# A change to a kernel

A Trainium2 kernel in Tile for eight cores. Each change is traced through the code before it is run; then its result is given, and at the end why.

## The inputs

From the reference program:

~~~python
kernel_name = 'mk_adaln_attn_ffn_d1_seqx_r4_553b1d'
~~~

The reference program's inputs, by name, type and shape, before any split over the cores:

~~~text
x: bfloat16 [8, 512, 256]
cond_1024: bfloat16 [8, 256]
L0_cond_Wx: bfloat16 [256, 256]
L0_cond_Wh: bfloat16 [256, 256]
L0_cond_b: bfloat16 [256]
L0_attn_A_log: bfloat16 [64]
L0_attn_D: bfloat16 [256]
L0_attn_C_re: bfloat16 [256, 64]
L0_attn_C_im: bfloat16 [256, 64]
L0_attn_log_dt: bfloat16 [256]
L0_cond2_W_f: bfloat16 [256, 256]
L0_cond2_b_f: bfloat16 [256]
L0_cond2_W_i: bfloat16 [256, 256]
L0_cond2_b_i: bfloat16 [256]
L0_cond2_W_h: bfloat16 [256, 256]
L0_cond2_b_h: bfloat16 [256]
L0_ffn_router_w: bfloat16 [256, 16]
L0_ffn_router_b: bfloat16 [16]
L0_ffn_w_gate: bfloat16 [16, 256, 352]
L0_ffn_w_up: bfloat16 [16, 256, 352]
L0_ffn_w_down: bfloat16 [16, 352, 256]
L0_ffn_sw_gate: bfloat16 [256, 352]
L0_ffn_sw_up: bfloat16 [256, 352]
L0_ffn_sw_down: bfloat16 [352, 256]
~~~

## The kernel

This version passes the check below.

~~~python
import ml_dtypes
import numpy as np
import concourse.bass as bass
import concourse.tile as tile
from concourse import mybir
from concourse.kernels.custom_comms.mesh import tile_mesh_allgather_device
F32, F16, BF = mybir.dt.float32, mybir.dt.float16, mybir.dt.bfloat16
U32, U16, I32 = mybir.dt.uint32, mybir.dt.uint16, mybir.dt.int32
AF = mybir.ActivationFunctionType
OP = mybir.AluOpType
AX = mybir.AxisListType
SYNC = mybir.DependencyInfo(mybir.DependencyClass.Sync, mybir.DependencyReason.DATA)
NOSYNC = mybir.DependencyInfo(mybir.DependencyClass.NoSync, mybir.DependencyReason.SCHED_ONLY)
GROUPS = [list(range(8))]
ALL = ("core_a", "core_b", "hbm")
WARM = 20
NSEG = 64
E = 16
NT = 23
CAP = 640.0
TOL = 2.0 ** -8
NFIX = 16
OOB = 2000.0
def input_shard_spec():
    return {
        "x": (ALL, None, None),
        "cond_1024": (ALL, None),
        "L0_attn_C_re": (ALL, None),
        "L0_attn_log_dt": (ALL,),
    }
def _tables():
    p = np.arange(128)
    base = 8 * (p % 64) + p // 64
    kk = np.arange(512)
    fwd = np.zeros((128, 4, 1024), np.float16)
    for g in range(4):
        t = base + 2 * g
        ang = np.pi * ((t[:, None] * (2 * kk[None, :] + 1)) % 2048) / 1024.0
        fwd[:, g, :512] = np.cos(ang)
        fwd[:, g, 512:] = np.sin(ang)
    l = np.arange(512)
    inv = np.zeros((128, 8, 512), np.float16)
    for q in range(4):
        k = 128 * q + p
        ang = np.pi * ((l[None, :] * (2 * k[:, None] + 1)) % 2048) / 1024.0
        inv[:, q, :] = np.cos(ang)
        inv[:, 4 + q, :] = np.sin(ang)
    return fwd, inv, base.astype(np.float32)
def kernel(tc, ins, outs):
    nc = tc.nc
    V, S, P, G, D = nc.vector, nc.scalar, nc.tensor, nc.gpsimd, nc.sync
    fwd_np, inv_np, base_np = _tables()
    fwd_d = nc.inline_tensor(fwd_np, name="dft_fwd")
    inv_d = nc.inline_tensor(inv_np, name="dft_inv")
    eyeb_d = nc.inline_tensor(np.eye(128).astype(ml_dtypes.bfloat16), name="eye_b")
    c_tri, c_base, c_row, c_iota, c_thr, c_tau, c_dst, c_g2 = 0, 128, 256, 384, 400, 404, 428, 432
    cst_np = np.zeros((128, 440), np.float32)
    cst_np[:, c_tri:c_tri + 128] = np.triu(np.ones((128, 128)), 1)
    cst_np[:, c_base:c_base + 128] = base_np
    cst_np[:, c_row:c_row + 128] = np.arange(128)
    cst_np[:, c_iota:c_iota + E] = np.arange(E)
    cst_np[:, c_thr:c_thr + 4] = 128 * np.arange(4)
    cst_np[:, c_tau:c_tau + NT] = np.arange(NT)
    cst_np[:, c_dst:c_dst + 4] = 8 * np.arange(128)[:, None] + 2 * np.arange(4)[None, :] + 1 - OOB
    cst_np[:, c_g2:c_g2 + 8] = (np.arange(2)[:, None] + 2 * np.arange(4)[None, :]).reshape(8)
    cst_d = nc.inline_tensor(cst_np, name="consts")
    lower = (np.arange(8)[None, :] < np.arange(8)[:, None]).astype(np.float32)
    mask_d = nc.inline_tensor(np.tile(lower, (1, 128)), name="lowmask")
    xin, out = ins["x"], outs[0]
    pid = nc.sync.partition_id()
    with tc.sbuf_pool(name="sb", bufs=1) as sb, tc.sbuf_pool(name="wk", bufs=2) as wk, \
            tc.psum_pool(name="ps", bufs=1) as ps:
        def pt(tag, shape=(128, 512), dt=F32, name=None):
            return ps.tile(list(shape), dt, tag=tag, bufs={"a": 2, "u": 4, "t": 2}[tag], name=name or "ps_" + tag)
        x_t = sb.tile([128, 4, 256], BF, name="x_t")
        D.dma_start(out=x_t[:], in_=xin[0].rearrange("(i p) d -> p i d", p=128))
        eyeb = sb.tile([128, 128], BF, name="eyeb")
        S.dma_start(out=eyeb[:], in_=eyeb_d[:, :])
        Wx = sb.tile([128, 2, 256], BF, name="Wx")
        D.dma_start(out=Wx[:], in_=ins["L0_cond_Wx"].rearrange("(k p) h -> p k h", p=128))
        Wh = sb.tile([128, 2, 256], BF, name="Wh")
        S.dma_start(out=Wh[:], in_=ins["L0_cond_Wh"].rearrange("(k p) h -> p k h", p=128))
        brow = sb.tile([128, 256], BF, name="brow")
        G.memset(brow[:], 0.0)
        row0 = sb.tile([2, 128], BF, name="row0")
        D.dma_start(out=row0[:], in_=ins["cond_1024"][0].rearrange("(k p) -> k p", p=128))
        G.dma_start(out=brow[0:1, :], in_=ins["L0_cond_b"].rearrange("(o d) -> o d", o=1))
        dtb = sb.tile([128, 16], BF, name="dtb")
        alb = sb.tile([128, 1], BF, name="alb")
        for h in range(2):
            D.dma_start(out=alb[64 * h:64 * h + 64, :], in_=ins["L0_attn_A_log"].rearrange("(n o) -> n o", o=1))
            D.dma_start(out=dtb[64 * h:64 * h + 64, :],
                        in_=ins["L0_attn_log_dt"][16 * h:16 * h + 16].rearrange("(o m) -> o m", o=1).to_broadcast([64, 16]))
        rows = sb.tile([8, 128], BF, name="rows")
        for i, n in enumerate(["L0_attn_D", "L0_cond2_b_f", "L0_cond2_b_i", "L0_cond2_b_h"]):
            G.dma_start(out=rows[2 * i:2 * i + 2, :], in_=ins[n].rearrange("(k p) -> k p", p=128))
        cst = sb.tile([128, 440], F32, name="cst")
        D.dma_start(out=cst[:], in_=cst_d[:, :])
        C16 = sb.tile([16, 2, 64], BF, name="C16")
        G.dma_start(out=C16[:], in_=ins["L0_attn_C_re"].rearrange("(h m) n -> m h n", h=2))
        fwd = sb.tile([128, 4, 1024], F16, name="fwd")
        D.dma_start(out=fwd[:], in_=fwd_d[:, :, :])
        gw_n = {}
        for n in ("W_f", "W_i", "W_h"):
            gw_n[n] = sb.tile([128, 2, 256], BF, name="n" + n)
            D.dma_start(out=gw_n[n][:], in_=ins["L0_cond2_" + n].rearrange("(k p) d -> p k d", p=128))
        inv = sb.tile([128, 8, 512], F16, name="inv", tag="inv")
        D.dma_start(out=inv[:], in_=inv_d[:, :, :])
        lmask = sb.tile([128, 8], F32, name="lmask")
        D.dma_start(out=lmask[:], in_=mask_d[bass.ds(pid, 1), :].rearrange("o (p r) -> (o p) r", p=128))
        rw = sb.tile([128, 2, E], BF, name="rw")
        D.dma_start(out=rw[:], in_=ins["L0_ffn_router_w"].rearrange("(k p) e -> p k e", p=128))
        rbp = sb.tile([128, E], BF, name="rbp")
        G.memset(rbp[:], 0.0)
        D.dma_start(out=rbp[0:1, :], in_=ins["L0_ffn_router_b"].rearrange("(o e) -> o e", o=1))
        wg = sb.tile([128, E + 1, 2, 352], BF, name="wg")
        wu = sb.tile([128, E + 1, 2, 352], BF, name="wu")
        wd = sb.tile([128, E + 1, 3, 256], BF, name="wd")
        G.memset(wd[96:128, :, 2, :], 0.0)
        for (t, n) in ((wg, "gate"), (wu, "up")):
            D.dma_start(out=t[:, E, :, :], in_=ins["L0_ffn_sw_" + n].rearrange("(k p) f -> p k f", p=128))
        D.dma_start(out=wd[:, E, 0:2, :], in_=ins["L0_ffn_sw_down"][0:256].rearrange("(k p) f -> p k f", p=128))
        D.dma_start(out=wd[0:96, E, 2, :], in_=ins["L0_ffn_sw_down"][256:352])
        for e in range(E):
            D.dma_start(out=wg[:, e, :, :], in_=ins["L0_ffn_w_gate"][e].rearrange("(k p) f -> p k f", p=128))
            D.dma_start(out=wu[:, e, :, :], in_=ins["L0_ffn_w_up"][e].rearrange("(k p) f -> p k f", p=128))
            D.dma_start(out=wd[:, e, 0:2, :], in_=ins["L0_ffn_w_down"][e, 0:256].rearrange("(k p) f -> p k f", p=128))
            if e % 4 == 3:
                D.dma_start(out=wd[0:96, e - 3:e + 1, 2, :], in_=ins["L0_ffn_w_down"][e - 3:e + 1, 256:352].rearrange("e p f -> p e f"))
        ones_s = sb.tile([128, 128], BF, name="ones_s")
        V.memset(ones_s[:], 1.0)
        ones4 = sb.tile([128, 256], BF, name="ones4")
        G.memset(ones4[:], 1.0)
        zero = sb.tile([128, 512], F32, name="zero")
        G.memset(zero[:], 0.0)
        epsb = sb.tile([128, 1], F32, name="epsb")
        V.memset(epsb[:], 1e-8)
        xP = sb.tile([128, 2, 8, NSEG + 3], BF, name="xP")
        V.memset(xP[:, :, :, 0:3], 0.0)
        xT = xP[:, :, :, 3:]
        for h in range(2):
            px = pt("a", (128, 512), BF, "px")
            for i in range(4):
                P.transpose(px[:, 128 * i:128 * i + 128], x_t[:, i, 128 * h:128 * h + 128], eyeb[:])
            dst, src = xT[:, h].rearrange("p s k -> p k s"), px[:].rearrange("p (k s) -> p k s", s=8)
            if h:
                S.activation(out=dst, in_=src, func=AF.Copy)
            else:
                V.tensor_copy(out=dst, in_=src)
        h0v = sb.tile([128, 2], F32, name="h0v")
        vec = sb.tile([128, 8], F32, name="vec")
        Dv, bfv, biv, bhv = (vec[:, 2 * i:2 * i + 2] for i in range(4))
        eyeh = sb.tile([128, 128], F16, name="eyeh")
        V.tensor_copy(out=eyeh[:], in_=eyeb[:])
        hA = [sb.tile([128, 2, 2, 32], F16, name=f"hs{i}") for i in range(2)]
        uT = sb.tile([128, 2, 8, NSEG], F16, name="uT")
        latest = {}
        def seq(engine, inst):
            if engine in latest:
                tc.add_manual_dep(inst.ins, latest[engine].ins.name, NOSYNC, reason="in the order written")
            latest[engine] = inst
            return inst
        def mm(*args, **kw):
            return seq("PE", P.matmul(*args, skip_group_check=True, **kw))
        def turn_pe(*args):
            return seq("PE", P.transpose(*args))
        def act(**kw):
            return seq("ACT", S.activation(**kw))
        u4 = sb.tile([128, 4, 256], F16, name="u4")
        todo = []
        def fft_turn(U, g):
            pu = pt("a", (128, 256), F16, "pu")
            for h in range(2):
                turn_pe(pu[:, 128 * h:128 * h + 128],
                        uT[:, h, 2 * g:2 * g + 2, :].rearrange("p s k -> p (s k)"), eyeh[:])
            V.tensor_copy(out=u4[:, g, :], in_=pu[:])
            todo.extend((U, g, q) for q in (0, 4, 1, 5, 2, 6, 3, 7))
        def fft_queue(n):
            for U, g, q in todo[:n]:
                mm(U[q % 4][:, q // 4, :], lhsT=fwd[:, g, 128 * q:128 * q + 128], rhs=u4[:, g, :],
                   start=(g == 0 and q < 4), stop=(g == 3))
            del todo[:n]
        trib = sb.tile([128, 128], BF, name="trib")
        V.tensor_copy(out=trib[:], in_=cst[:, c_tri:c_tri + 128])
        i128 = sb.tile([128, 128], BF, name="i128")
        V.tensor_copy(out=i128[:], in_=cst[:, c_row:c_row + 128])
        alpha = sb.tile([128, 1], F32, name="alpha")
        dts = sb.tile([128, 16], F32, name="dts")
        nad = sb.tile([128, 16], F32, name="nad")
        arg2 = sb.tile([128, 16, 2, 4], F32, name="arg2")
        E2r = sb.tile([128, 16, 2, 4], F32, name="E2r")
        E2 = sb.tile([128, 16, 2, 2, 4], F16, name="E2")
        G.memset(E2[:], 0.0)
        E1 = sb.tile([128, 16, 2, 64], F16, name="E1", tag="e4")
        Kt = sb.tile([128, 4, 32], F16, name="Kt")
        Kmy = sb.tile([128, 256], F16, name="Kmy")
        Kall = sb.tile([128, 8, 256], F16, name="Kall")
        gwT = {}
        diagD = sb.tile([128, 2, 128], BF, name="diagD")
        def k_scales():
            pv = pt("u", (128, 8), BF, "pv")
            turn_pe(pv[:], rows[:], eyeb[0:8, 0:8])
            V.tensor_copy(out=vec[:], in_=pv[:])
            pc = pt("u", (128, 16), BF, "pc")
            turn_pe(pc[:], C16[:].rearrange("m h n -> m (h n)"), eyeb[0:16, 0:16])
            act(out=alpha[:], in_=alb[:], func=AF.Exp)
            act(out=dts[:], in_=dtb[:], func=AF.Exp)
            V.tensor_scalar(out=nad[:], in0=dts[:], scalar1=alpha[:], scalar2=-1.0, op0=OP.mult, op1=OP.mult)
            V.tensor_tensor(out=arg2[:].rearrange("p m s g -> p m (s g)"), in0=nad[:].unsqueeze(2).to_broadcast([128, 16, 8]),
                            in1=cst[:, c_g2:c_g2 + 8].unsqueeze(1).to_broadcast([128, 16, 8]), op=OP.mult)
            return pc
        def k_phases(pc):
            act(out=E2r[:], in_=arg2[:], func=AF.Exp)
            for h in range(2):
                half = slice(64 * h, 64 * h + 64)
                V.tensor_tensor(out=E2[half, :, h].rearrange("p m s g -> p m (s g)"), in0=E2r[half].rearrange("p m s g -> p m (s g)"),
                                in1=pc[half].unsqueeze(2).to_broadcast([64, 16, 8]), op=OP.mult)
        def k_rates(c):
            arg1 = wk.tile([128, 2, 64], F32, name="arg1", bufs=3)
            V.tensor_tensor(out=arg1[:], in0=nad[:, 2 * c:2 * c + 2].unsqueeze(2).to_broadcast([128, 2, 64]),
                            in1=cst[:, c_base:c_base + 64].unsqueeze(1).to_broadcast([128, 2, 64]), op=OP.mult)
            act(out=E1[:, 2 * c:2 * c + 2, 0, :], in_=arg1[:], func=AF.Exp)
            V.tensor_copy(out=E1[:, 2 * c:2 * c + 2, 1, :], in_=E1[:, 2 * c:2 * c + 2, 0, :])
        kps = {}
        def k_times(part):
            if part == 0:
                kps["pk"] = pt("u", (128, 16, 2, 2, 4), F32, "pk")
            pk = kps["pk"]
            for m in range(4 * part, 4 * part + 4):
                mm(pk[:, m].rearrange("p h s g -> p (h s g)"), lhsT=E1[:, m].rearrange("p s k -> p (s k)"),
                   rhs=E2[:, m].rearrange("p h s g -> p (h s g)"), start=(m == 0), stop=(m == 15))
            if part == 3:
                for s2 in range(2):
                    half = slice(64 * s2, 64 * s2 + 64)
                    for h in range(2):
                        V.tensor_copy(out=Kt[half, :, 16 * h:16 * h + 16].rearrange("p g m -> p m g"), in_=pk[half, :, h, s2, :])
        def k_spectrum(part):
            if part == 0:
                kps["pkf"] = pt("u", (128, 8, 32), F32, "pkf")
            pkf = kps["pkf"]
            for q in (part,):
                for g in range(4):
                    mm(pkf[:, q, :], lhsT=fwd[:, g, 128 * q:128 * q + 128], rhs=Kt[:, g, :],
                       start=(q == 0 and g == 0), stop=(g == 3))
            if part == 7:
                V.tensor_scalar(out=Kmy[:], in0=pkf[:].rearrange("p q m -> p (q m)"), scalar1=1.0 / 512.0, scalar2=None, op0=OP.mult)
                tile_mesh_allgather_device(tc, Kall[:], Kmy[:], "R p f -> S p R f", replica_groups=GROUPS)
        def gate_weights(n):
            gwT[n] = sb.tile([128, 2, 256], BF, name="T" + n)
            pw = pt("t", (128, 2, 256), BF, "pw")
            for k in range(2):
                for h in range(2):
                    turn_pe(pw[:, k, 128 * h:128 * h + 128], gw_n[n][:, h, 128 * k:128 * k + 128], eyeb[:])
            V.tensor_copy(out=gwT[n][:], in_=pw[:])
        xw = []
        def x_part(half, part):
            if part == 0:
                xw.append(pt("t", (128, 4, 2, 2, 32), F32, f"xw{half}"))
            m, k = part // 3, part % 3
            o = xw[half][:, :, :, m, :].rearrange("p s h k -> p (s h) k")
            if k < 2:
                rhs = xT[:, k, 4 * half:4 * half + 4, :].rearrange("p s (h k) -> p s h k", h=2)
                mm(xw[half][:, :, :, m, :], lhsT=Wx[:, k, 128 * m:128 * m + 128], rhs=rhs, start=(part == 0), stop=False)
            else:
                mm(o, lhsT=brow[:, 128 * m:128 * m + 128], rhs=ones4[:].rearrange("p (s k) -> p s k", k=32), start=False, stop=False)
        between = {2 * j: [] for j in range(WARM + 9)}
        between.update({2 * j + 1: [] for j in range(WARM + 9)})
        def at(j, i, f, *args):
            between[2 * j + i].append(lambda: f(*args))
        def scales():
            kps["pc"] = k_scales()
        at(2, 1, scales)
        at(4, 0, lambda: k_phases(kps["pc"]))
        for c in range(8):
            at(4 + (c + 1) // 2, (c + 1) % 2, k_rates, c)
        for c in range(6):
            at(3 + c, 0, x_part, 0, c)
            at(WARM + c // 2, 0, x_part, 1, c)
        for c in range(4):
            at(9 + c, 0, k_times, c)
        for c in range(8):
            at(13 + c, 0, k_spectrum, c)
        U = []
        def start_fft():
            U.extend(pt("u", (128, 2, 256), F32, f"U{i}") for i in range(4))
        at(WARM + 2, 1, start_fft)
        for g in range(4):
            at(WARM + 2 * g + 2, 1, fft_turn, U, g)
            if g < 3:
                for b in range(4):
                    at(WARM + 2 * g + 3 + b // 2, b % 2, fft_queue, 2)
        def fill(j):
            d = j - WARM
            s, sh = d % 8, d // 8
            pr = pt("a", (128, 2, 2, 32), F32, "pr")
            for m in range(2):
                for k in range(2):
                    mm(pr[:, :, m, :], lhsT=Wx[:, k, 128 * m:128 * m + 128],
                       rhs=xP[:, k, s, 3 + sh:3 + sh + NSEG].rearrange("p (h k) -> p h k", h=2),
                       start=(m == 0 and k == 0), stop=False)
                mm(pr[:, :, m, :], lhsT=brow[:, 128 * m:128 * m + 128], rhs=ones_s[:, 0:NSEG].rearrange("p (h k) -> p h k", h=2),
                   start=False, stop=(j == 0))
            return pr
        guess = sb.tile([128, 2, 2, 32], F16, name="guess")
        prev = None
        pr = fill(0)
        for j in range(WARM + 8):
            a = max(0, -(-(WARM - j) // 8))
            d = j - WARM
            nxt, pre = hA[(j + 1) % 2], pr[:] if j < WARM else xw[d // 4][:, d % 4]
            if j == WARM:
                G.tensor_copy(out=guess[:], in_=prev[:])
            for i in range(2):
                c0 = a if i == 0 else 0
                if prev is not None:
                    for k in range(2):
                        for m in range(2):
                            mm(pre[:, i, m, c0:], lhsT=Wh[:, k, 128 * m:128 * m + 128], rhs=prev[:, i, k, c0:],
                               start=False, stop=(k == 1))
                act(out=nxt[:, i, :, c0:], in_=pre[:, i, :, c0:], func=AF.Tanh)
                if j >= WARM:
                    V.tensor_copy(out=uT[:, :, d, 32 * i:32 * i + 32], in_=nxt[:, i])
                if i == 1 and j + 1 < WARM:
                    pr = fill(j + 1)
                if i == 1 and j == 0:
                    ph = pt("t", (128, 2), BF, "ph")
                    turn_pe(ph[:], row0[:], eyeb[0:2, 0:2])
                    V.tensor_copy(out=h0v[:], in_=ph[:])
                    for t in hA:
                        V.tensor_copy(out=t[:, 0, :, 0:3], in_=h0v[:].unsqueeze(2).to_broadcast([128, 2, 3]))
                for f in between[2 * j + i]:
                    f()
            prev = nxt
        for f in between[2 * (WARM + 8)] + between[2 * (WARM + 8) + 1]:
            f()
        fft_queue(32)
        for n in ("W_f", "W_i", "W_h"):
            gate_weights(n)
        for h in range(2):
            V.tensor_scalar(out=diagD[:, h, :], in0=eyeb[:], scalar1=Dv[:, h:h + 1], scalar2=None, op0=OP.mult)
        Us = sb.tile([128, 4, 2, 256], F16, name="Us", tag="e4")
        Y = sb.tile([128, 2, 4, 256], F16, name="Y")
        x1 = sb.tile([128, 2, 512], F16, name="x1")
        dummy = sb.tile([1, 4], F32, name="dummy")
        def conv(U, preload):
            if preload:
                S.activation(out=dummy[:, 0:1], in_=uT[0:1, 0, 7, 0:1], func=AF.Sigmoid)
            x1p = [pt("a", (128, 512), F32, "x1p") for h in range(2)]
            for h in range(2):
                P.matmul(x1p[h][:], lhsT=eyeb[:], rhs=xT[:, h].rearrange("p s k -> p k s"), start=True, stop=False)
                P.matmul(x1p[h][:], lhsT=diagD[:, h, :], rhs=uT[:, h].rearrange("p s k -> p k s"), start=False, stop=False)
            for i in range(4):
                S.activation(out=Us[:, i], in_=U[i][:], func=AF.Copy)
                uu = Us[:, i].rearrange("p c (r m) -> p c r m", m=32)
                kc, ks = (Kall[:, :, 32 * q:32 * q + 32].unsqueeze(1).to_broadcast([128, 2, 8, 32]) for q in (i, 4 + i))
                tA = wk.tile([128, 2, 256], F16, name="tA")
                tB = wk.tile([128, 2, 256], F16, name="tB")
                V.tensor_tensor(out=tA[:].rearrange("p c (r m) -> p c r m", m=32), in0=uu, in1=kc, op=OP.mult)
                (G if i == 1 else V).tensor_tensor(out=tB[:].rearrange("p c (r m) -> p c r m", m=32), in0=uu, in1=ks, op=OP.mult)
                V.tensor_tensor(out=Y[:, 0, i], in0=tA[:, 0], in1=tB[:, 1], op=OP.subtract)
                V.tensor_tensor(out=Y[:, 1, i], in0=tB[:, 0], in1=tA[:, 1], op=OP.add)
            for i in range(4):
                for c in range(2):
                    for h in range(2):
                        P.matmul(x1p[h][:], lhsT=Y[:, c, i, 128 * h:128 * h + 128], rhs=inv[:, 4 * c + i, :],
                                 start=False, stop=(i == 3 and c == 1))
            S.activation(out=x1[:, 0], in_=x1p[0][:], func=AF.Copy)
            V.tensor_copy(out=x1[:, 1], in_=x1p[1][:])
        conv(U, True)
        hT = sb.tile([128, 2, 512], F32, name="hT")
        hi = sb.tile([128, 2, 512], F16, name="hi")
        lo = sb.tile([128, 2, 512], F16, name="lo")
        gt = sb.tile([128, 16, 512], F32, name="gt", tag="big")
        sf, si, gs, tc1, fn, L, Gs, Q = ([gt[:, 2 * n + m, :] for m in range(2)] for n in range(8))
        r, Pn = gs, si
        for m in range(2):
            pg = {}
            for n, tg in (("W_f", "u"), ("W_i", "u"), ("W_h", "t")):
                pg[n] = pt(tg, (128, 512), F32, "pg" + n)
                for k in range(2):
                    P.matmul(pg[n][:], lhsT=gwT[n][:, k, 128 * m:128 * m + 128], rhs=x1[:, k, :],
                             start=(k == 0), stop=(k == 1))
            S.activation(out=sf[m], in_=pg["W_f"][:], func=AF.Sigmoid, bias=bfv[:, m:m + 1])
            last_sig = S.activation(out=si[m], in_=pg["W_i"][:], func=AF.Sigmoid, bias=biv[:, m:m + 1])
            V.tensor_tensor(out=gs[m], in0=sf[m], in1=si[m], op=OP.add)
            V.scalar_tensor_tensor(out=tc1[m], in0=pg["W_h"][:], scalar=bhv[:, m:m + 1], in1=si[m],
                                   op0=OP.add, op1=OP.mult)
        load_ln = S.preload_act_table_set("natural_log_exp_and_others")
        tc.add_manual_dep(load_ln.ins, last_sig.ins.name, NOSYNC, reason="one table switch")
        for m in range(2):
            ln = S.activation(out=gs[m], in_=gs[m], func=AF.Ln, bias=epsb[:])
            tc.add_manual_dep(ln.ins, load_ln.ins.name, NOSYNC, reason="one table switch")
            S.activation(out=r[m], in_=gs[m], func=AF.Exp, scale=-1.0)
        for m in range(2):
            V.tensor_tensor(out=fn[m], in0=sf[m], in1=r[m], op=OP.mult)
            G.tensor_tensor(out=tc1[m], in0=tc1[m], in1=r[m], op=OP.mult)
            S.activation(out=L[m], in_=fn[m], func=AF.Ln, bias=epsb[:])
            S.activation(out=fn[m], in_=fn[m], func=AF.Identity, bias=epsb[:])
        for m in range(2):
            V.tensor_tensor_scan(out=L[m], data0=L[m], data1=zero[:], initial=0.0, op0=OP.add, op1=OP.add)
            S.activation(out=Pn[m], in_=L[m], func=AF.Exp, scale=-1.0, bias=L[m][:, 511:512])
            S.activation(out=Q[m], in_=L[m], func=AF.Exp)
            V.tensor_tensor_scan(out=Gs[m], data0=tc1[m], data1=fn[m], initial=0.0, op0=OP.add, op1=OP.mult)
            V.tensor_tensor(out=Gs[m], in0=Gs[m], in1=Pn[m], op=OP.mult)
            V.scalar_tensor_tensor(out=hT[:, m], in0=Q[m], scalar=h0v[:, m:m + 1], in1=Gs[m], op0=OP.mult, op1=OP.add)
            S.activation(out=hi[:, m], in_=hT[:, m], func=AF.Copy)
            V.tensor_tensor(out=lo[:, m], in0=hT[:, m], in1=hi[:, m], op=OP.subtract)
        pl = pt("t", (128, 4, E), F32, "pl")
        for i in range(4):
            P.matmul(pl[:, i, :], lhsT=ones_s[:], rhs=rbp[:], start=(i == 0), stop=False, skip_group_check=True)
        for k in range(2):
            for hx in (hi, lo):
                for i in range(4):
                    P.matmul(pl[:, i, :], lhsT=hx[:, k, 128 * i:128 * i + 128], rhs=rw[:, k, :],
                             start=False, stop=(k == 1 and hx is lo), skip_group_check=True)
        lg = sb.tile([128, 4, E], F32, name="lg")
        V.tensor_copy(out=lg[:], in_=pl[:])
        m8 = sb.tile([128, 4, 8], F32, name="m8")
        i8 = sb.tile([128, 4, 8], U32, name="i8")
        for i in range(4):
            V.max(out=m8[:, i, :], in_=lg[:, i, :])
            V.max_index(out=i8[:, i, :], in_max=m8[:, i, :], in_values=lg[:, i, :])
        ix = sb.tile([128, 2, 4], F32, name="ix")
        V.tensor_copy(out=ix[:], in_=i8[:, :, 0:2].rearrange("p i k -> p k i"))
        iota = cst[:, c_iota:c_iota + E]
        oh = sb.tile([128, 2, 4, E], F32, name="oh")
        V.tensor_tensor(out=oh[:], in0=iota.unsqueeze(1).unsqueeze(1).to_broadcast([128, 2, 4, E]),
                        in1=ix[:].unsqueeze(3).to_broadcast([128, 2, 4, E]), op=OP.is_equal)
        Mb = sb.tile([128, 4, E], BF, name="Mb")
        V.tensor_tensor(out=Mb[:], in0=oh[:, 0], in1=oh[:, 1], op=OP.add)
        ptot = pt("t", (128, E), F32, "ptot")
        for i in range(4):
            P.matmul(ptot[:], lhsT=ones_s[:], rhs=Mb[:, i, :], start=(i == 0), stop=(i == 3))
        cnt = sb.tile([128, E], F32, name="cnt")
        V.tensor_copy(out=cnt[:], in_=ptot[:])
        ppos = pt("t", (128, 4, E), F32, "ppos")
        P.matmul(ppos[:], lhsT=trib[:], rhs=Mb[:], start=True, stop=False, skip_group_check=True)
        for i in range(3):
            for i2 in range(i + 1, 4):
                P.matmul(ppos[:, i2, :], lhsT=ones_s[:], rhs=Mb[:, i, :], start=False, stop=(i == 2), skip_group_check=True)
        gtm = sb.tile([128, E, 4], F32, name="gtm")
        V.tensor_tensor(out=gtm[:], in0=cnt[:].unsqueeze(2).to_broadcast([128, E, 4]),
                        in1=cst[:, c_thr:c_thr + 4].unsqueeze(1).to_broadcast([128, E, 4]), op=OP.is_gt)
        ntl = sb.tile([128, E], F32, name="ntl")
        V.reduce_sum(out=ntl[:], in_=gtm[:], axis=AX.X)
        tend = sb.tile([128, E], F32, name="tend")
        V.tensor_tensor_scan(out=tend[:], data0=ntl[:], data1=zero[:, 0:E], initial=0.0, op0=OP.add, op1=OP.add)
        tau = cst[:, c_tau:c_tau + NT]
        etm = sb.tile([1, NT, E], F32, name="etm")
        V.tensor_tensor(out=etm[:], in0=tend[0:1].unsqueeze(1).to_broadcast([1, NT, E]),
                        in1=tau[0:1].unsqueeze(2).to_broadcast([1, NT, E]), op=OP.is_le)
        eti = sb.tile([1, NT + 1], I32, name="eti")
        etf = sb.tile([1, NT + 1], F32, name="etf")
        V.reduce_sum(out=etf[:, 0:NT], in_=etm[:], axis=AX.X)
        V.tensor_copy(out=etf[:, NT:NT + 1], in_=tend[0:1, E - 1:E])
        V.tensor_copy(out=eti[:], in_=etf[:])
        gst = sb.tile([128, E], F32, name="gst")
        V.tensor_tensor(out=gst[:], in0=tend[:], in1=ntl[:], op=OP.subtract)
        gsl = sb.tile([128, 4, E], F32, name="gsl")
        V.scalar_tensor_tensor(out=gsl[:], in0=gst[:].unsqueeze(1).to_broadcast([128, 4, E]), scalar=128.0, in1=ppos[:],
                               op0=OP.mult, op1=OP.add)
        slot = sb.tile([128, 2, 4], F32, name="slot")
        tmp = sb.tile([128, 2, 4, E], F32, name="slot_tmp")
        V.tensor_tensor(out=tmp[:], in0=oh[:], in1=gsl[:].unsqueeze(1).to_broadcast([128, 2, 4, E]), op=OP.mult)
        V.reduce_sum(out=slot[:], in_=tmp[:], axis=AX.X)
        aa = sb.tile([128, 2, NT, 4], F32, name="aa")
        for k in range(2):
            V.scalar_tensor_tensor(out=aa[:, k], in0=tau.unsqueeze(2).to_broadcast([128, NT, 4]), scalar=-128.0,
                                   in1=slot[:, k].unsqueeze(1).to_broadcast([128, NT, 4]), op0=OP.mult, op1=OP.add)
        V.scalar_tensor_tensor(out=aa[:], in0=aa[:], scalar=-128.0, in1=aa[:], op0=OP.mult, op1=OP.max)
        stau = sb.tile([128, NT, 4], BF, name="stau")
        routed = V.tensor_tensor(out=stau[:], in0=aa[:, 0], in1=aa[:, 1], op=OP.min)
        in0t = sb.tile([128, NT, 4], F32, name="in0t")
        V.tensor_tensor(out=in0t[:], in0=aa[:, 0], in1=aa[:, 1], op=OP.is_lt)
        rdst = sb.tile([128, NT, 4], F16, name="rdst")
        V.tensor_tensor(out=rdst[:], in0=cst[:, c_dst:c_dst + 4].unsqueeze(1).to_broadcast([128, NT, 4]), in1=in0t[:], op=OP.subtract)
        _, ev = nc.values_load_multi_w_load_instructions(
            eti[0:1, 0:NFIX], engines=[mybir.EngineType.PE], min_val=0, max_val=E,
            skip_runtime_bounds_check_because="a count of at most 16 thresholds")
        ev = list(ev)
        htok = sb.tile([128, 4, 256], F16, name="htok")
        pht = pt("a", (128, 4, 256), F16, "pht")
        for k in range(2):
            for i in range(4):
                P.transpose(pht[:, i, 128 * k:128 * k + 128], hi[:, k, 128 * i:128 * i + 128], eyeh[:])
        for i2 in range(2):
            S.activation(out=htok[:, 2 * i2:2 * i2 + 2, :], in_=pht[:, 2 * i2:2 * i2 + 2, :], func=AF.Copy)
        call = sb.tile([128, 8, E], F32, name="call")
        tile_mesh_allgather_device(tc, call[:], cnt[:], "R p f -> S p R f", replica_groups=GROUPS)
        dl = sb.tile([128, 4, E], F32, name="dl")
        V.tensor_tensor(out=dl[:], in0=lg[:], in1=m8[:, :, 0:1].to_broadcast([128, 4, E]), op=OP.subtract)
        ex = sb.tile([128, 4, E], F32, name="ex")
        last_exp = S.activation(out=ex[:], in_=dl[:], func=AF.Exp)
        basep = sb.tile([128, 4, 256], F32, name="basep", tag="e4")
        acts = sb.tile([128, 3, 512], BF, name="acts")
        for f in range(3):
            w_f = min(128, 352 - 128 * f)
            pgt = pt("u", (128, 512), F32, "pgt")
            pup = pt("u", (128, 512), F32, "pup")
            for k in range(2):
                P.matmul(pgt[0:w_f, :], lhsT=wg[:, E, k, 128 * f:128 * f + w_f], rhs=hi[:, k, :], start=(k == 0), stop=(k == 1))
            for k in range(2):
                P.matmul(pup[0:w_f, :], lhsT=wu[:, E, k, 128 * f:128 * f + w_f], rhs=hi[:, k, :], start=(k == 0), stop=(k == 1))
            sg = wk.tile([128, 512], BF, name="sg", bufs=2)
            sl = S.activation(out=sg[0:w_f, :], in_=pgt[0:w_f, :], func=AF.Silu)
            tc.add_manual_dep(sl.ins, last_exp.ins.name, NOSYNC, reason="one table switch")
            ml = V.tensor_tensor(out=acts[0:w_f, f, :], in0=pup[0:w_f, :], in1=sg[0:w_f, :], op=OP.mult)
            tc.add_manual_dep(ml.ins, routed.ins.name, NOSYNC, reason="routing first")
        for i2 in range(2):
            po = pt("a", (128, 2, 256), F32, "po")
            for ii in range(2):
                i = 2 * i2 + ii
                for k in range(2):
                    P.matmul(po[:, ii, 128 * k:128 * k + 128], lhsT=x1[:, k, 128 * i:128 * i + 128], rhs=eyeh[:],
                             start=(ii == 0 and k == 0), stop=False, skip_group_check=True)
                    P.matmul(po[:, ii, 128 * k:128 * k + 128], lhsT=hi[:, k, 128 * i:128 * i + 128], rhs=eyeh[:],
                             start=False, stop=False, skip_group_check=True)
                for f in range(3):
                    w_f = min(128, 352 - 128 * f)
                    P.matmul(po[:, ii, :], lhsT=acts[0:w_f, f, 128 * i:128 * i + 128], rhs=wd[0:w_f, E, f, :],
                             start=False, stop=(f == 2), skip_group_check=True)
            S.activation(out=basep[:, 2 * i2:2 * i2 + 2, :], in_=po[:], func=AF.Copy)
        comb = nc.dram_tensor("comb", [1024, 256], BF)
        acts3 = [sb.tile([128, 384], BF, name=f"act{i}") for i in range(3)]
        for t in acts3:
            G.memset(t[:, 352:384], 0.0)
        pidx = pt("t", (128, NT), F32, "pidx")
        scat = []
        def dispatch(t):
            Pm = wk.tile([128, 4, 128], F16, name="Pm", bufs=3)
            V.tensor_tensor(out=Pm[:], in0=i128[:].unsqueeze(1).to_broadcast([128, 4, 128]),
                            in1=stau[:, t, :].unsqueeze(2).to_broadcast([128, 4, 128]), op=OP.is_equal)
            pxs = pt("a", (128, 2, 128), F32, "pxs")
            for k in range(2):
                for i in range(4):
                    P.matmul(pxs[:, k, :], lhsT=htok[:, i, 128 * k:128 * k + 128], rhs=Pm[:, i, :],
                             start=(k == 0 and i == 0), stop=(i == 3), skip_group_check=True)
            for i in range(4):
                P.matmul(pidx[:, t:t + 1], lhsT=Pm[:, i, :], rhs=rdst[:, t, i:i + 1],
                         start=(t == 0 and i == 0), stop=(i == 3), skip_group_check=True)
            Xs = wk.tile([128, 2, 128], BF, name="Xs", bufs=3)
            S.activation(out=Xs[:], in_=pxs[:], func=AF.Copy)
            return Xs
        def upgate(t, Xs):
            pgt = pt("u", (128, 352), F32, "pgt")
            pup = pt("u", (128, 352), F32, "pup")
            for (pp_, w_) in ((pgt, wg), (pup, wu)):
                for k in range(2):
                    P.matmul(pp_[:], lhsT=Xs[:, k, :], rhs=w_[:, bass.ds(ev[t], 1), k, :].rearrange("p o f -> p (o f)"),
                             start=(k == 0), stop=(k == 1))
            sg = wk.tile([128, 352], BF, name="sgr", bufs=3)
            S.activation(out=sg[:], in_=pgt[:], func=AF.Silu)
            act = acts3[t % 3]
            V.tensor_tensor(out=act[:, 0:352], in0=pup[:], in1=sg[:], op=OP.mult)
            return act,
        def turn(t, act):
            pat = pt("t", (128, 3, 128), BF, "pat")
            for f in range(3):
                P.transpose(pat[:, f, :], act[:, 128 * f:128 * f + 128], eyeb[:])
            actT = wk.tile([128, 3, 128], BF, name="actT", bufs=3)
            V.tensor_copy(out=actT[:], in_=pat[:])
            return actT,
        def down(t, actT):
            py = pt("a", (128, 256), F32, "py")
            for f in range(3):
                P.matmul(py[:], lhsT=actT[:, f, :], rhs=wd[:, bass.ds(ev[t], 1), f, :].rearrange("p o f -> p (o f)"),
                         start=(f == 0), stop=(f == 2))
            dsti = wk.tile([128, 1], U32, name="dsti", bufs=4)
            V.tensor_scalar(out=dsti[:], in0=pidx[:, t:t + 1], scalar1=OOB, scalar2=None, op0=OP.add)
            ysb = wk.tile([128, 256], BF, name="ysb", bufs=4)
            S.activation(out=ysb[:], in_=py[:], func=AF.Copy)
            scat.append(G.indirect_dma_start(out=comb[:, :], out_offset=bass.IndirectOffsetOnAxis(ap=dsti[:], axis=0),
                                             in_=ysb[:], in_offset=None, bounds_check=1023, oob_is_err=False))
        def experts(t0, t1):
            st = {}
            for it in range(t0, t1 + 3):
                if t0 <= it - 3:
                    down(it - 3, *st.pop(it - 3))
                if t0 <= it - 2 < t1:
                    st[it - 2] = turn(it - 2, *st[it - 2])
                if t0 <= it - 1 < t1:
                    st[it - 1] = upgate(it - 1, st[it - 1])
                if it < t1:
                    st[it] = dispatch(it)
        experts(0, NFIX)
        Z = sb.tile([128, 4], F32, name="Z")
        zi = V.reduce_sum(out=Z[:], in_=ex[:], axis=AX.X)
        tc.add_manual_dep(zi.ins, routed.ins.name, NOSYNC, reason="routing first")
        t2e = sb.tile([128, 4, E], F32, name="t2e")
        zi = V.tensor_tensor(out=t2e[:], in0=ex[:], in1=oh[:, 1], op=OP.mult)
        tc.add_manual_dep(zi.ins, routed.ins.name, NOSYNC, reason="routing first")
        e2 = sb.tile([128, 4], F32, name="e2")
        V.reduce_sum(out=e2[:], in_=t2e[:], axis=AX.X)
        den = sb.tile([128, 4], F32, name="den")
        V.scalar_tensor_tensor(out=den[:], in0=Z[:], scalar=1e-9, in1=e2[:], op0=OP.mult, op1=OP.add)
        V.tensor_scalar(out=den[:], in0=den[:], scalar1=1.0, scalar2=None, op0=OP.add)
        v = sb.tile([128, 2, 4], F32, name="v")
        V.reciprocal(out=v[:, 0, :], in_=den[:])
        V.tensor_tensor(out=v[:, 1, :], in0=v[:, 0, :], in1=e2[:], op=OP.mult)
        offm = sb.tile([128, E, 8], F32, name="offm")
        V.tensor_tensor(out=offm[:], in0=call[:].rearrange("p r e -> p e r"),
                        in1=lmask[:].unsqueeze(1).to_broadcast([128, E, 8]), op=OP.mult)
        off = sb.tile([128, E], F32, name="off")
        V.reduce_sum(out=off[:], in_=offm[:], axis=AX.X)
        pos = sb.tile([128, 4, E], F32, name="pos")
        V.scalar_tensor_tensor(out=pos[:], in0=gst[:].unsqueeze(1).to_broadcast([128, 4, E]), scalar=-128.0, in1=gsl[:],
                               op0=OP.mult, op1=OP.add)
        V.tensor_tensor(out=pos[:], in0=pos[:], in1=off[:].unsqueeze(1).to_broadcast([128, 4, E]), op=OP.add)
        V.tensor_scalar(out=pos[:], in0=pos[:], scalar1=CAP, scalar2=None, op0=OP.is_lt)
        wt = sb.tile([128, 2, 4], F32, name="wt")
        V.tensor_tensor(out=tmp[:], in0=oh[:], in1=pos[:].unsqueeze(1).to_broadcast([128, 2, 4, E]), op=OP.mult)
        V.reduce_sum(out=wt[:], in_=tmp[:], axis=AX.X)
        V.tensor_tensor(out=wt[:], in0=wt[:], in1=v[:], op=OP.mult)
        dgw = sb.tile([128, 2, 4, 128], F16, name="dgw")
        for k in range(2):
            for i in range(4):
                G.tensor_scalar(out=dgw[:, k, i, :], in0=eyeh[:], scalar1=wt[:, k, i:i + 1], scalar2=None, op0=OP.mult)
        for a in range(len(scat)):
            for b in range(a):
                tc.declare_no_dep(scat[a].ins, scat[b].ins, reason="their rows are disjoint")
        crow = sb.tile([128, 8, 256], BF, name="crow", tag="inv")
        ld = D.dma_start(out=crow[:], in_=comb[:, :].rearrange("(p r) c -> p r c", p=128))
        for a in scat:
            tc.add_manual_dep(ld.ins, a.ins.name, mybir.DependencyInfo(mybir.DependencyClass.Sync, mybir.DependencyReason.DATA), reason="rows scattered")
        mine = sb.tile([128, 4, 256], BF, name="mine")
        for i2 in range(2):
            po = pt("a", (128, 2, 256), F32, "po")
            first = True
            for ii in range(2):
                i = 2 * i2 + ii
                for k in range(2):
                    P.matmul(po[:, ii, :], lhsT=dgw[:, k, i, :], rhs=crow[:, 2 * i + k, :],
                             start=first, stop=(k == 1), skip_group_check=True)
                    first = False
            V.tensor_tensor(out=mine[:, 2 * i2:2 * i2 + 2, :], in0=po[:], in1=basep[:, 2 * i2:2 * i2 + 2, :], op=OP.add)
        every = sb.tile([128, 8, 1024], BF, name="every", tag="big")
        tile_mesh_allgather_device(tc, every[:], mine[:].rearrange("p i c -> p (i c)"), "R p f -> S p R f", replica_groups=GROUPS)
        for r8 in range(8):
            D.dma_start(out=out[r8].rearrange("(i p) c -> p i c", p=128), in_=every[:, r8, :].rearrange("p (i c) -> p i c", c=256))
~~~

## The check

Each version is built for the chip and then run in the instruction-level simulator with its race detector on. The run must end, and the outputs must be finite and agree with the reference within bounds. A version can fail by a data race, a semaphore race, a deadlock, NaN or inf, wrong values, a read of memory that it has not written, or a refusal by the build. The simulator fills memory that was never written with NaN and refuses most reads of bytes that still belong to an earlier tile. Tile gives a tile its slot at its first write; tiles of one tag take their slots in the order in which the code first writes them, while other ready work may be reordered; a deadlock over slots is found when the kernel is built.

## Change 1, to the kernel above

~~~diff
--- before.py
+++ after.py
@@ -315,9 +315,10 @@
                 if prev is not None:
                     for k in range(2):
                         for m in range(2):
-                            mm(pre[:, i, m, c0:], lhsT=Wh[:, k, 128 * m:128 * m + 128], rhs=prev[:, i, k, c0:],
-                               start=False, stop=(k == 1))
-                act(out=nxt[:, i, :, c0:], in_=pre[:, i, :, c0:], func=AF.Tanh)
+                            x = mm(pre[:, i, m, c0:], lhsT=Wh[:, k, 128 * m:128 * m + 128], rhs=prev[:, i, k, c0:],
+                                   start=False, stop=(k == 1))
+                            tc.declare_no_dep(x.ins, other.ins, reason="the other half of the segments")
+                other = act(out=nxt[:, i, :, c0:], in_=pre[:, i, :, c0:], func=AF.Tanh)
                 if j >= WARM:
                     V.tensor_copy(out=uT[:, :, d, 32 * i:32 * i + 32], in_=nxt[:, i])
                 if i == 1 and j + 1 < WARM:
~~~

### Trace

1. The diff has one hunk, in the recurrence loop.
 - Each of the four `Wh` matmuls of a half is now bound to `x`, with the same operands and flags.
 - After each one, `tc.declare_no_dep(x.ins, other.ins, ...)` removes the edge between that matmul and the Tanh last traced.
 - The Tanh is now bound to `other`. Places touched: PSUM tiles `pr` (tag "a") and `xw` (tag "t"), and the SBUF tiles `hA`. No shape, tag or index changes.

2. Is `other` bound before its first use? At j=0 `prev` is None, so both halves skip the matmuls; `other` becomes act(0,0), then act(0,1). The first use is j=1, i=0, with `other` = act(0,1). The name is bound, and `x` replaces nothing that is read later.

3. Which pairs lose their edge? At (j,1) the matmuls lose act(j,0). At (j,0) they lose act(j-1,1). Trips: (1,0) loses act(0,1); (1,1) loses act(1,0); (10,1) loses act(10,0); (27,0) loses act(26,1); (27,1) loses act(27,0). The argument order, later instruction then earlier, matches `tc.declare_no_dep(scat[a].ins, scat[b].ins, ...)`.

4. Does a dropped pair share SBUF bytes? mm(j,1) reads `prev[:, 1, k, c0:]`, while act(j,0) writes `nxt[:, 0, :, c0:]`, the other `hA` tile. mm(j,0) reads `prev[:, 0, k, c0:]`, while act(j-1,1) wrote `prev[:, 1, ...]`: same tile, other half. Tile dims are [128, 2, 2, 32], so the half index separates 64-element blocks. The true input of mm(j,i) is act(j-1,i), which was traced two Tanhs earlier and keeps its edge. No stale state is read in SBUF.

5. Does a dropped pair share PSUM bytes? mm(j,1) writes `pre[:, 1, m, c0:]`; act(j,0) reads `pre[:, 0, :, c0:]`. The bytes are disjoint: half 0 holds 2*32*4 = 256 bytes and half 1 the next 256.

6. Does a dropped pair share a bank? `pr` is (128, 2, 2, 32) F32, 512 bytes per partition, inside one 2 KiB bank, and all 128 partitions are used, so all four quadrants are common. `xw[half]` is (128, 4, 2, 2, 32) F32: 4*2*2*32*4 = 2048 bytes, exactly one bank. The Trainium skill's PSUM page says a TensorE write and a ScalarE read in the same bank and quadrant at once raise `PSUM_COLLISION`, even at disjoint columns, and that the hardware does not arbitrate. Disjoint halves are therefore no protection.

7. Does another edge still order mm(j,1) against act(j,0)? Take j=10.
 - `seq("PE", ...)` puts mm(10,1) behind mm(10,0) and any callbacks on PE; `seq` keeps one chain per engine and gives no edge from ACT to PE.
 - act(10,0) needs mm(10,0) complete and follows act(9,1) on ACT.
 - mm(10,1) needs act(9,1), the writer of `prev[:, 1]`.
 - `fill(11)` is traced after act(10,1) and uses the other "a" slot, so it adds no wait in front of mm(10,1).

 Nothing makes mm(10,1) wait for act(10,0). Both become ready around the end of act(9,1): the matmuls write the bank while the Tanh reads it.

8. What of the (j,0) pairs? For j<=20 act(j-1,1) reads the previous `pr`, another live tile, hence another bank. From j=21 to 23, and 25 to 27, both sides lie in the same `xw[d // 4]` bank: mm(21,0) writes `xw[0][:, 1, 0]` while act(20,1) reads `xw[0][:, 0, 1]`. mm(21,0) waits only for act(20,0), so this is a second family of overlaps. At j=24 the tile changes to `xw[1]`.

9. Could the suspicion close through Tile's own tracking? Its bank tracker serialises same-bank accesses of two engines within a tensor, and that serialising edge is the one each of the four matmuls is told to drop. At (1,1) the first such pair already occurs: `pr` of step 1, with act(1,0) reading.

10. Other outcomes: no slot, tag or allocation changes, so no space or slot deadlock is added; operands are as before, so no build rule is newly met. Values read have their writers ordered (step 4), so wrong numbers could only follow from the collision itself.

11. Weighing: the unordered PE write and ACT read of one PSUM bank, first at (1,1) and repeated on every later step, comes before anything else and does not depend on a rare schedule. The forecast is a data race in the form of a PSUM bank conflict.

Verdict before the run: it fails with a data race (chance of passing: 12 in 100).

### Result

The version failed with a data race.

~~~text
concourse.bass_interp.WorkerRaceCondition: Worker process crashed during simulation: 1 (exit code 1), 3 (exit code 1), 4 (exit code 1), 5 (exit code 1), 6 (exit code 1), 7 (exit code 1), 8 (exit code 1)
Worker 1 raised bass_rust.PsumBankConflict: PSUM bank conflict (core 0): Activation READ(pr_266) and the earlier PE WRITE(pr_266) both use PSUM bank 1, partitions 0-31, and nothing orders them: the earlier instruction is PE instruction #58 and engine Activation is only synchronized with PE instructions through #50. Two engines may not access one 2048-byte PSUM bank within the same 32-partition quadrant at the same time, reads included and whether or not their bytes overlap (here partitions 0-127 on PE and 0-127 on Activation): the bank is one single-ported RAM per partition and the hardware do [cut]
Prior Instruction I-286 :  PE Matmult out=[dt.float32@pr_266_set+96:[[128, 128], [1, 32]]] in=[dt.float16@hs1_237_set+96:[[128, 128], [1, 32]], dt.bfloat16@Wh_111_set+384:[[512, 128], [1, 128]]] start_tensor_calc=False stop_tensor_calc=True tile_size=(128, 128) tile_position=(0, 0) ldweights=False  update:S[PE_88]+=4 layer=timed_kernel
Current Instruction I-282 : ACT Activation wait:S[PE_88]>=25 out=[dt.float16@hs0_236_set+3:[[128, 128], [32, 2], [1, 29]]] in=[dt.float32@pr_266_set+3:[[128, 128], [32, 2], [1, 29]], 0, 1, 0] func=ActivationFunctionType.Tanh  update:S[Activation_88]++1 layer=timed_kernel
Prior Instruction Traceback:
File "kernel.py", line 318, in kernel
x = mm(pre[:, i, m, c0:], lhsT=Wh[:, k, 128 * m:128 * m + 128], rhs=prev[:, i, k, c0:],
File "kernel.py", line 
~~~

## Trying a fix

Steps 5 to 7 found this fault. PE instruction I-286 writes half 1 of `pr_266` (offset 96) while Activation I-282, the Tanh of half 0, reads `pr_266` (offset 3) in bank 1, ordered only through PE #50, not #58. The halves need separate banks, in `xw` too (step 8).

~~~diff
--- before.py
+++ after.py
@@ -256,10 +256,10 @@
         def x_part(half, part):
             if part == 0:
-                xw.append(pt("t", (128, 4, 2, 2, 32), F32, f"xw{half}"))
+                xw.append(pt("t", (128, 8, 2, 32), F32, f"xw{half}"))
             m, k = part // 3, part % 3
-            o = xw[half][:, :, :, m, :].rearrange("p s h k -> p (s h) k")
+            o = xw[half][:, :, m, :]
             if k < 2:
-                rhs = xT[:, k, 4 * half:4 * half + 4, :].rearrange("p s (h k) -> p s h k", h=2)
-                mm(xw[half][:, :, :, m, :], lhsT=Wx[:, k, 128 * m:128 * m + 128], rhs=rhs, start=(part == 0), stop=False)
+                rhs = xT[:, k, :, 32 * half:32 * half + 32]
+                mm(o, lhsT=Wx[:, k, 128 * m:128 * m + 128], rhs=rhs, start=(part == 0), stop=False)
             else:
                 mm(o, lhsT=brow[:, 128 * m:128 * m + 128], rhs=ones4[:].rearrange("p (s k) -> p s k", k=32), start=False, stop=False)
@@ -276,5 +276,5 @@
         for c in range(6):
             at(3 + c, 0, x_part, 0, c)
-            at(WARM + c // 2, 0, x_part, 1, c)
+            at(9 + c, 0, x_part, 1, c)
         for c in range(4):
             at(9 + c, 0, k_times, c)
@@ -293,12 +293,13 @@
             d = j - WARM
             s, sh = d % 8, d // 8
-            pr = pt("a", (128, 2, 2, 32), F32, "pr")
-            for m in range(2):
-                for k in range(2):
-                    mm(pr[:, :, m, :], lhsT=Wx[:, k, 128 * m:128 * m + 128],
-                       rhs=xP[:, k, s, 3 + sh:3 + sh + NSEG].rearrange("p (h k) -> p h k", h=2),
-                       start=(m == 0 and k == 0), stop=False)
-                mm(pr[:, :, m, :], lhsT=brow[:, 128 * m:128 * m + 128], rhs=ones_s[:, 0:NSEG].rearrange("p (h k) -> p h k", h=2),
-                   start=False, stop=(j == 0))
+            pr = [pt(tg, (128, 2, 32), F32, "pr" + tg) for tg in ("a", "u")]
+            for h in range(2):
+                b = 3 + sh + 32 * h
+                for m in range(2):
+                    for k in range(2):
+                        mm(pr[h][:, m, :], lhsT=Wx[:, k, 128 * m:128 * m + 128], rhs=xP[:, k, s, b:b + 32],
+                           start=(m == 0 and k == 0), stop=False)
+                    mm(pr[h][:, m, :], lhsT=brow[:, 128 * m:128 * m + 128], rhs=ones_s[:, 0:32],
+                       start=False, stop=(j == 0))
             return pr
         guess = sb.tile([128, 2, 2, 32], F16, name="guess")
@@ -308,5 +309,5 @@
             a = max(0, -(-(WARM - j) // 8))
             d = j - WARM
-            nxt, pre = hA[(j + 1) % 2], pr[:] if j < WARM else xw[d // 4][:, d % 4]
+            nxt, pre = hA[(j + 1) % 2], pr if j < WARM else [w[:, d] for w in xw]
             if j == WARM:
                 G.tensor_copy(out=guess[:], in_=prev[:])
@@ -316,8 +317,8 @@
                     for k in range(2):
                         for m in range(2):
-                            x = mm(pre[:, i, m, c0:], lhsT=Wh[:, k, 128 * m:128 * m + 128], rhs=prev[:, i, k, c0:],
+                            x = mm(pre[i][:, m, c0:], lhsT=Wh[:, k, 128 * m:128 * m + 128], rhs=prev[:, i, k, c0:],
                                    start=False, stop=(k == 1))
                             tc.declare_no_dep(x.ins, other.ins, reason="the other half of the segments")
-                other = act(out=nxt[:, i, :, c0:], in_=pre[:, i, :, c0:], func=AF.Tanh)
+                other = act(out=nxt[:, i, :, c0:], in_=pre[i][:, :, c0:], func=AF.Tanh)
                 if j >= WARM:
                     V.tensor_copy(out=uT[:, :, d, 32 * i:32 * i + 32], in_=nxt[:, i])
~~~

Each half now has its own bank: `pr` in tags "a" and "u", and `xw[i]` with eight steps of half i, exactly 2048 bytes. Every dropped pair lies in different banks. PSUM stays at eight banks. The risk is tag "u", where `pkf` stays live across several `pr` tiles; `pidx` already stays live so beside `pat` in "t". `xw[1]` must be complete before step 20, and is filled at steps 9 to 14. These risks look small. Chance of passing: 86 in 100.

The patched version passed the check.

The run confirms that one bank per half clears the race, and that tag "u" carries the extra `pr` tiles without a deadlock. This cures the fault: the other half's Tanh and the `Wh` matmuls no longer share a bank. It adds no wait between the halves. It gives up the combined fill: twelve matmuls a step instead of six. No hunk was tested alone, and the patched version was not run on a chip.

## Why change 1 failed

The rule is the Trainium skill's, on its PSUM page: no two of TensorE, ScalarE and VectorE may access one bank and quadrant at the same time, whichever bytes they touch. Before the change, Tile's same-bank edge from the other half's Tanh to these matmuls gave that order. On a chip such an overlap raises an error without arbitration, and colliding reads mostly return wrong data. The failing version on a chip is not run.

The trace in hindsight. The forecast was right. Steps 6 and 7 decided it, and both hold. Step 8's second family, inside `xw` from j=21, is not run, since the simulation stopped earlier; the patched version lacks it because `xw[i]` is per half. Step 9 rested on the builder's behaviour; the message confirms that nothing replaced the dropped edge. In the patched version the declarations stay, but the pairs they name share neither SBUF bytes nor a PSUM bank, so they remove no order that a chip needs.

To carry over. When a change removes a dependency because two PSUM accesses touch disjoint bytes, check whether the two accesses are on different engines, lie in one 2 KiB bank and quadrant, and have no other order between them. The rule comes from the Trainium skill's PSUM page and the message: disjoint columns do not help.
